# A change to a kernel

A Trainium2 kernel in raw Bass. Each change is traced through the code before it is run; then its result is given, and at the end why.

## The inputs

The reference program's inputs, by name, type and shape:

~~~text
L0_attn_x: float32 [2, 2048, 512]
L0_attn_Wq: float32 [512, 512]
L0_attn_Wkv: float32 [512, 128]
L0_attn_Wk: float32 [128, 512]
L0_attn_Wv: float32 [128, 512]
L0_attn_Wo: float32 [512, 512]
L0_ffn_gate_w: float32 [512, 32]
L0_ffn_w_gate: float32 [32, 512, 352]
L0_ffn_w_up: float32 [32, 512, 352]
L0_ffn_w_down: float32 [32, 352, 512]
L0_ffn_sw_gate: float32 [512, 704]
L0_ffn_sw_up: float32 [512, 704]
L0_ffn_sw_down: float32 [704, 512]
L1_attn_W_in: float32 [512, 1536]
L1_attn_b_in: float32 [1536]
L1_attn_W_out: float32 [512, 512]
L1_attn_b_out: float32 [512]
L1_attn_gamma: float32 [512]
L1_attn_beta: float32 [512]
L1_ffn_router_weight: float32 [8, 512]
L1_ffn_sh_gate: float32 [2048, 512]
L1_ffn_sh_up: float32 [2048, 512]
L1_ffn_sh_down: float32 [512, 2048]
L1_ffn_r_gate: float32 [256, 512]
L1_ffn_r_up: float32 [256, 512]
L1_ffn_r_down: float32 [512, 256]
~~~

## The kernel

This version passes the check below. Parts that the changes do not touch are left out, as marked.

~~~python
from contextlib import ExitStack
import concourse.bass as bass
import numpy as np
from concourse import mybir
ALU = mybir.AluOpType
ACT = mybir.ActivationFunctionType
AX = mybir.AxisListType
F32 = mybir.dt.float32
F32R = mybir.dt.float32r
I32 = mybir.dt.int32
U32 = mybir.dt.uint32
P = 128
D = 512
KC = D // P
# ... lines 15 to 18 left out
G = GT * P
GROUPS = T // G
# ... lines 21 to 27 left out
E, TOPK, NG, TOPG, EPG = 32, 6, 4, 2, 8
# ... lines 29 to 45 left out
class Env:
    pass
def mask_table():
    def row(i, own_first):
        qi = i * P + np.arange(P)[:, None]
        own_k, prev_k = i * P + np.arange(P)[None, :], (i - 1) * P + np.arange(P)[None, :]
        own = (own_k <= qi)
        prev = (qi - prev_k < WINDOW) & (prev_k >= (0 if i == 0 else PERSIST))
        pers = np.full((P, PERSIST), i > 0)
        return np.concatenate([own, pers, prev] if own_first else [prev, pers, own], 1)
    rows = [row(0, True), row(1, False), row(2, False), row(4, True)]
    return np.where(np.stack(rows), 0.0, NEG).astype(np.float32)
def scope(nc, adopted=()):
    ctx, sems = ExitStack(), list(adopted)
    def clear():
        if sems:
            nc.clear_and_free_semaphores(sems)
            nc.all_engine_barrier()
    ctx.callback(clear)
    def sem(name):
        sems.append(nc.alloc_semaphore(name))
        return sems[-1]
    sb = lambda name, shape, dt=F32: ctx.enter_context(nc.sbuf_tensor(name, shape, dt))
    ps = lambda name, shape, dt=F32: ctx.enter_context(nc.psum_tensor(name, shape, dt))
    return ctx, sb, ps, sem
def f(ap):
    return ap.bitcast(F32)
def mm3(pe, out, lhs, rhs, first, last, **kw):
    pe.matmul(out, lhs[0], rhs[1], start=first, stop=False, **kw)
    pe.matmul(out, lhs[1], rhs[0], start=False, stop=False, **kw)
    return pe.matmul(out, lhs[0], rhs[0], start=False, stop=last, **kw)
class Chain:
    def __init__(self, eng, sem, base=0):
        self.eng, self.sem, self.base, self.n = eng, sem, base, 0
    def __call__(self, ins):
        self.n += 1
        return ins.then_inc(self.sem, 1)
    def wait(self):
        self.eng.wait_ge(self.sem, self.base + self.n)
def at(ap, i):
    rest = " ".join("bcdefg"[:len(ap.shape) - 1])
    first = rest.split()[0]
    return ap[bass.ds(i, 1)].rearrange(f"a {rest} -> (a {first}) {' '.join(rest.split()[1:])}")
def rstd_chain(dve, c, mv, r, tmp):
    c(dve.reciprocal(r[:, :], r[:, :]))
    c.wait()
    c(dve.tensor_tensor(tmp[:, :], r[:, :], r[:, :], ALU.mult))
    c.wait()
    c(dve.tensor_tensor(tmp[:, :], tmp[:, :], mv, ALU.mult))
    c.wait()
    c(dve.tensor_scalar(tmp[:, :], tmp[:, :], -0.5, 1.5, ALU.mult, ALU.add))
    c.wait()
    c(dve.tensor_tensor(r[:, :], r[:, :], tmp[:, :], ALU.mult))
    c.wait()
def phase_front(nc, env):
    ctx, sb, ps, sem = scope(nc)
    RING = 6
    GE = GT * E
    x_v = env.x.rearrange("(g j p) d -> g p j d", p=P, j=GT)
    xn_v = env.xn_d[0:T, :].rearrange("(g j p) d -> g p j d", p=P, j=GT)
    v_v = env.v_d.rearrange("(g j p) d -> g p j d", p=P, j=GT)
    items = [("T", 0, j) for j in range(GT)]
    for g in range(GROUPS):
        items += [("R", g, 0), ("W", g, 0)] + [("Q", g, m) for m in range(4)]
        items += [("T", g + 1, j) for j in range(GT)] if g + 1 < GROUPS else []
        items += [("K", g, m) for m in range(4)] + [("V", g, j) for j in range(GT)]
    place = {it: n for n, it in enumerate(items)}
    on_act = [n for n, it in enumerate(items) if it[0] != "R"]
    on_dve = [n for n, it in enumerate(items) if it[0] != "V"]
    act_count = {n: i + 1 for i, n in enumerate(on_act)}
    dve_count = {n: i + 1 for i, n in enumerate(on_dve)}
    with ctx:
        x_sb = [sb(f"f_x{i}", [P, GT, D]) for i in range(2)]
        xn = [sb(f"f_xn{i}", [P, GT, D]) for i in range(2)]
        xT = [[sb(f"f_xT{i}{h}", [P, KC, G], F32R) for h in range(2)] for i in range(2)]
        q = [sb(f"f_q{i}", [P, 4, 2, G], F32R) for i in range(2)]
        k = sb("f_k", [P, 4, 2, G], F32R)
        vst = [sb(f"f_v{i}", [P, GT, NH, HD]) for i in range(2)]
        lat = [sb(f"f_lat{h}", [P, G], F32R) for h in range(2)]
        wq = [sb(f"f_wq{h}", [P, KC, D], F32R) for h in range(2)]
# ... lines 126 to 132 stand in the diff
        lgT = sb("f_lgT", [E, G])
        lc = sb("r_lc", [P, GT, NG, EPG])
        gmax = sb("r_gmax", [P, GT, NG])
        beats, ties = (sb("r_" + n, [P, GT, NG, NG]) for n in ("beats", "ties"))
        rank = sb("r_rank", [P, GT, NG])
        lower = sb("r_lower", [P, NG, NG])
        i8 = sb("r_i8", [P, GT, 8], U32)
        hot = sb("r_hot", [P, GT, TOPK, E])
        hit = sb("r_hit", [P, GT, E])
        before = sb("r_before", [P, P])
        ones = sb("r_ones", [P, P])
        spare = sb("r_spare", [IDROW, P, 2])
        zrow = env.gu_raw0[:, 0:D]
        bank = [ps(f"f_ps{i}", [P, D]) for i in range(RING)]
        psL = ps("f_psL", [P, GE])
        psC = ps("f_psC", [P, 2, GE])
        raw = xn[1][:, :, :].rearrange("p j d -> p (j d)")
        raws, at_ = {}, 0
        for n, c, w in (("wg", KC, E), ("wkv", KC, LAT), ("wk", 1, D), ("wv", 1, D)):
            raws[n] = raw[:, at_:at_ + c * w].rearrange("p (c n) -> p c n", c=c)
            at_ += c * w
        raws["wq"] = vst[1][:, :, :, :].rearrange("p j h d -> p j (h d)")
        weights = {"wg": (env.gate_w, wg), "wkv": (env.Wkv, wkv), "wq": (env.Wq, wq), "wk": (env.Wk, wk), "wv": (env.Wv, wv)}
        order = {n: i for i, n in enumerate(weights)}
        w_in = {n: sem(f"f_{n}_in") for n in weights}
        w_hi, w_split = sem("f_w_hi"), sem("f_w_split")
        built, filled = sem("f_built"), sem("f_filled")
        x_in = [sem(f"f_x_in{i}") for i in range(2)]
        normed, var_ready, root_ready = sem("f_normed"), sem("f_var_ready"), sem("f_root_ready")
        step = sem("f_step")
        full, hi_done, lo_done = sem("f_full"), sem("f_hi_done"), sem("f_lo_done")
        xn_out, xT_out, q_out, v_out = ([sem(f"f_{n}_out{i}") for i in range(2)] for n in ("xn", "xT", "q", "v"))
        k_out = sem("f_k_out")
        l_full, l_used, chosen, hits = sem("f_l_full"), sem("f_l_used"), sem("f_chosen"), sem("f_hits")
        hot_step, counted, c_used = sem("f_hot"), sem("f_counted"), sem("f_c_used")
        block = ctx.enter_context(nc.Block())
        def released(eng, n):
            if items[n][0] == "V":
                eng.wait_ge(hi_done, act_count[n])
            else:
                eng.wait_ge(lo_done, dve_count[n])
        def dest(n, h):
            kind, g, j = items[n]
            b = g % 2
            if kind == "T":
                return xT[b][h][:, :, j * P:(j + 1) * P]
            if kind == "W":
                return lat[h][:, :]
            if kind in "QK":
                return (q[b] if kind == "Q" else k)[:, j, h, :]
            return vst[b][:, j, :, :]
        def psum(n):
            src = bank[n % RING][:, :]
            kind = items[n][0]
            if kind == "T":
                return src.rearrange("p (c t) -> p c t", c=KC)
            return src.rearrange("p (h d) -> p h d", d=HD) if kind == "V" else src
        @block.sync
        def _(sp):
            def x_load(g):
                sp.dma_start(x_sb[g % 2][:, :, :], x_v[g]).then_inc(x_in[g % 2], 16)
            def w_load(n):
                src = weights[n][0]
                sp.dma_start(raws[n], src.rearrange("(c p) n -> p c n", p=P)).then_inc(w_in[n], 16)
            def normed_out(g):
                sp.wait_ge(normed, g + 1)
                sp.dma_start(xn_v[g], xn[g % 2][:, :, :]).then_inc(xn_out[g % 2], 16)
                if g + 2 < GROUPS:
                    x_load(g + 2)
            def turned_out(g):
                sp.wait_ge(lo_done, dve_count[place["T", g, GT - 1]])
                for h in range(2):
                    sp.dma_start(env.xT_d[h, g], f(xT[g % 2][h][:, :, :])).then_inc(xT_out[g % 2], 16)
            def heads_out(g, w):
                sp.wait_ge(lo_done, dve_count[place["QK"[w], g, 3]])
                for h in range(2):
                    sp.dma_start(env.qk_d[w, h, :, g * G:(g + 1) * G].rearrange("(m p) t -> p m t", p=P),
                                 f((k if w else q[g % 2])[:, :, h, :])).then_inc(k_out if w else q_out[g % 2], 16)
            def values_out(g):
                sp.wait_ge(hi_done, act_count[place["V", g, GT - 1]])
# ... lines 213 to 269 left out
                c.wait()
                c(pool.tensor_tensor(hit[:, :, :], hot[:, :, 0, :], hot[:, :, 1, :], ALU.add))
                c.wait()
                pool.tensor_tensor(hit[:, :, :], hit[:, :, :], hot[:, :, 2, :], ALU.add).then_inc(hits, 1)
        @block.scalar
        def _(act):
            def w_upper(n):
                act.wait_ge(w_in[n], 16)
                act.activation(weights[n][1][0][:, :, :], raws[n], ACT.Copy).then_inc(w_hi, 1)
            def root(g):
                act.wait_ge(var_ready, g + 1)
                act.activation(rstd[:, :], var[:, :], ACT.Sqrt).then_inc(root_ready, 1)
            def hi(kind, g, j):
                n = place[kind, g, j]
                if j == 0 and kind == "K" and g:
                    act.wait_ge(k_out, 32 * g)
                if j == 0 and g >= 2:
                    if kind == "V":
                        act.wait_ge(v_out[g % 2], 16 * (g // 2))
                    elif kind in "TQ":
                        act.wait_ge({"T": xT_out, "Q": q_out}[kind][g % 2], 32 * (g // 2))
                act.wait_ge(full, n + 1)
                act.activation(dest(n, 0), psum(n), ACT.Copy).then_inc(hi_done, 1)
            w_upper("wg")
            w_upper("wkv")
            root(0)
            w_upper("wq")
            for j in range(GT):
                hi("T", 0, j)
            w_upper("wk")
            w_upper("wv")
            for g in range(GROUPS):
                hi("W", g, 0)
                hi("Q", g, 0)
                if g + 1 < GROUPS:
                    root(g + 1)
                hi("Q", g, 1)
                hi("Q", g, 2)
                hi("Q", g, 3)
                if g + 1 < GROUPS:
                    for j in range(GT):
                        hi("T", g + 1, j)
                for m in range(4):
                    hi("K", g, m)
                for j in range(GT):
                    hi("V", g, j)
        @block.vector
        def _(dve):
            c = Chain(dve, step)
            def do(ins):
                c(ins)
                c.wait()
            def w_lower(n):
                dve.wait_ge(w_hi, order[n] + 1)
                hi_, lo_ = weights[n][1]
                dve.tensor_tensor(lo_[:, :, :], raws[n], f(hi_[:, :, :]), ALU.subtract).then_inc(w_split, 1)
            def stats(g):
                dve.wait_ge(x_in[g % 2], 16 * (g // 2 + 1))
                for j in range(GT):
                    c(dve.bn_stats(st[:, j, :], x_sb[g % 2][:, j, :]))
            def variance(g):
                c.wait()
                for j in range(GT):
                    c(dve.bn_aggr(mv[:, j, :], st[:, j, :]))
                c.wait()
                dve.tensor_scalar(var[:, :], mv[:, :, 1], EPS, None, ALU.add).then_inc(var_ready, 1)
            def normalize(g):
                b = g % 2
                dve.wait_ge(root_ready, g + 1)
                rstd_chain(dve, c, var[:, :], rstd, tmp)
                if g >= 2:
                    dve.wait_ge(xn_out[b], 16 * (g // 2))
                for j in range(GT):
                    ins = dve.tensor_scalar(xn[b][:, j, :], x_sb[b][:, j, :], mv[:, j, 0:1], rstd[:, j:j + 1],
                                            ALU.subtract, ALU.mult)
                ins.then_inc(normed, 1)
            def lo(kind, g, j):
                n = place[kind, g, j]
                dve.wait_ge(hi_done, act_count[n])
                dve.tensor_tensor(dest(n, 1), psum(n), f(dest(n, 0)), ALU.subtract).then_inc(lo_done, 1)
# ... lines 350 to 356 stand in the diff
                                    ALU.min, ALU.max))
                c.wait()
                dve.sem_inc(l_used, 1)
                do(dve.tensor_reduce(gmax[:, :, :], lc[:, :, :, :], AX.X, ALU.max))
                other = gmax[:, :, :].unsqueeze(2).to_broadcast([P, GT, NG, NG])
                own = gmax[:, :, :].unsqueeze(3).to_broadcast([P, GT, NG, NG])
                if g == 0:
                    dve.wait_ge(built, 12)
                c(dve.tensor_tensor(beats[:, :, :, :], other, own, ALU.is_gt))
                do(dve.tensor_tensor(ties[:, :, :, :], other, own, ALU.is_equal))
                do(dve.tensor_tensor(ties[:, :, :, :], ties[:, :, :, :],
                                     lower[:, :, :].unsqueeze(1).to_broadcast([P, GT, NG, NG]), ALU.mult))
                do(dve.tensor_tensor(beats[:, :, :, :], beats[:, :, :, :], ties[:, :, :, :], ALU.add))
                do(dve.tensor_reduce(rank[:, :, :], beats[:, :, :, :], AX.X, ALU.add))
                do(dve.tensor_scalar(rank[:, :, :], rank[:, :, :], TOPG - 0.5, NEG, ALU.is_gt, ALU.mult))
                do(dve.tensor_tensor(lc[:, :, :, :], lc[:, :, :, :],
                                     rank[:, :, :].unsqueeze(3).to_broadcast([P, GT, NG, EPG]), ALU.add))
            def experts_best(g):
                flat = lc[:, :, :, :].rearrange("p t g e -> p t (g e)")
                for t in range(GT):
                    c(dve.max(env.v8[:, g * GT + t, :], flat[:, t, :]))
                c.wait()
                for t in range(GT):
                    c(dve.max_index(i8[:, t, :], env.v8[:, g * GT + t, :], flat[:, t, :]))
                c.wait()
                tiles = slice(g * GT, (g + 1) * GT)
                do(dve.tensor_copy(env.i8f[:, tiles, :], i8[:, :, :]))
                if g:
                    dve.wait_ge(hits, g)
                dve.tensor_tensor(hot[:, :, :, :],
                                  env.i8f[:, tiles, 0:TOPK].unsqueeze(3).to_broadcast([P, GT, TOPK, E]),
                                  env.eid[:, :].unsqueeze(1).unsqueeze(1).to_broadcast([P, GT, TOPK, E]),
                                  ALU.is_equal).then_inc(chosen, 1)
            def counts_out(g):
                dve.wait_ge(counted, g + 1)
                dve.tensor_copy(env.pos[:, g * GT:(g + 1) * GT, :].rearrange("p t e -> p (t e)"), psC[:, 0, :])
                dve.tensor_copy(env.cnt[:, :, g * GT:(g + 1) * GT].rearrange("p e t -> p t e"),
                                psC[:, 1, :].rearrange("p (t e) -> p t e", e=E)).then_inc(c_used, 1)
            stats(0)
            variance(0)
            w_lower("wg")
            w_lower("wkv")
            normalize(0)
            w_lower("wq")
            for j in range(GT):
                lo("T", 0, j)
            w_lower("wk")
            w_lower("wv")
            for g in range(GROUPS):
                more = g + 1 < GROUPS
                logits_out(g)
                if more:
                    stats(g + 1)
                lo("W", g, 0)
                if more:
                    variance(g + 1)
                lo("Q", g, 0)
                if not more:
                    groups_best(g)
                    experts_best(g)
                if more:
                    normalize(g + 1)
                lo("Q", g, 1)
                if g:
                    counts_out(g - 1)
                lo("Q", g, 2)
                if more:
                    groups_best(g)
                lo("Q", g, 3)
                if more:
                    for j in range(GT):
                        lo("T", g + 1, j)
                    experts_best(g)
                for m in range(4):
                    lo("K", g, m)
            counts_out(GROUPS - 1)
        @block.tensor
        def _(pe):
            def out(n):
                if n >= RING:
                    released(pe, n - RING)
                return bank[n % RING]
            def turn(g):
                pe.wait_ge(normed, g + 1)
                for j in range(GT):
                    o = out(place["T", g, j])
                    for c in range(KC):
                        ins = pe.transpose(o[:, c * P:(c + 1) * P], xn[g % 2][:, j, c * P:(c + 1) * P], env.ident[:, :])
                    ins.then_inc(full, 1)
            def weights_ready(g, n):
                if g == 0:
                    pe.wait_ge(w_split, order[n] + 1)
            def logits_turned(g):
                pe.wait_ge(lo_done, dve_count[place["R", g, 0]])
                if g:
                    pe.wait_ge(l_used, g)
                for j in range(GT):
                    ins = pe.transpose(psL[:, j * E:(j + 1) * E], lgT[:, j * P:(j + 1) * P], env.ident[0:E, 0:E])
                ins.then_inc(l_full, 1)
            def count(g):
                pe.wait_ge(hits, g + 1)
                if g:
                    pe.wait_ge(c_used, g)
                rhs = hit[:, :, :].rearrange("p t e -> p (t e)")
                pe.matmul(psC[:, 0, :], before[:, :], rhs, start=True, stop=True)
                pe.matmul(psC[:, 1, :], ones[:, :], rhs, start=True, stop=True).then_inc(counted, 1)
            pe.wait_ge(built, 12)
            turn(0)
            for g in range(GROUPS):
                x2 = lambda c, t: [xT[g % 2][h][:, c, t] for h in range(2)]
                pe.wait_ge(lo_done, dve_count[place["T", g, GT - 1]])
# ... lines 468 to 474 stand in the diff
                for c in range(KC):
                    ins = mm3(pe, o[:, :], [wkv[h][:, c, :] for h in range(2)], x2(c, slice(0, G)), c == 0, c == KC - 1)
                ins.then_inc(full, 1)
                logits_turned(g)
                weights_ready(g, "wq")
                for m in range(4):
                    o = out(place["Q", g, m])
                    for c in range(KC):
                        ins = mm3(pe, o[:, :], [wq[h][:, c, m * P:(m + 1) * P] for h in range(2)],
                                  x2(c, slice(0, G)), c == 0, c == KC - 1)
                    ins.then_inc(full, 1)
                    if m == 0 and g:
                        count(g - 1)
                if g + 1 < GROUPS:
                    turn(g + 1)
                pe.wait_ge(lo_done, dve_count[place["W", g, 0]])
                weights_ready(g, "wk")
                for m in range(4):
                    o = out(place["K", g, m])
                    mm3(pe, o[:, :], [wk[h][:, 0, m * P:(m + 1) * P] for h in range(2)],
                        [lat[h][:, :] for h in range(2)], True, True).then_inc(full, 1)
                if g + 1 == GROUPS:
                    count(g)
                weights_ready(g, "wv")
                for j in range(GT):
                    o = out(place["V", g, j])
                    mm3(pe, o[:, :], [lat[h][:, j * P:(j + 1) * P] for h in range(2)],
                        [wv[h][:, 0, :] for h in range(2)], True, True).then_inc(full, 1)
def phase_attend(nc, env):
    ctx, sb, ps, sem = scope(nc)
    R = 4
    QR = 3
    N = TILES * NH
    HH = NH // 2
    GH = 4
    NGR = NH // GH
    KW = PERSIST + P
    W = 2 * P + PERSIST
    ST = 3 * HD
    LAG = 5
    SR = 3
    AHEAD = 6
    PR = 3
    TR = 10
    CH = (0, P + PERSIST)
    ON_ACT = (1, 3, 5)
    ON_DVE = tuple(p for p in range(HH) if p not in ON_ACT)
    with ctx:
        qs = [sb(f"a_q{i}", [ST, NH, P], F32R) for i in range(QR)]
        ks = sb("a_k", [ST, R, NH, KW], F32R)
        vb = [sb(f"a_v{i}", [P, NH, HD]) for i in range(R)]
        kp = sb("a_kp", [ST, B, NH, PERSIST], F32R)
        vd = sb("a_vd", [P, B, 2, HD])
        vp = [sb(f"a_vp{i}", [P, 2, HH, HD]) for i in range(B)]
        sel = sb("a_sel", [P, NGR, GH, HD])
        mask = [sb(f"a_mask{i}", [P, W]) for i in range(4)]
        rl = [sb(f"a_rl{i}", [P, P]) for i in range(2)]
        wo = [sb(f"a_wo{h}", [P, KC, D], F32R) for h in range(2)]
        place = env.i8f, env.eid, env.pos
        wraw = env.raw_gu0[:, :, :, :].rearrange("p c a m -> p (c a m)")[:, 0:KC * D].rearrange("p (c n) -> p c n", c=KC)
        k_once, v_once, mask_in, wo_in = sem("a_k_once"), sem("a_v_once"), sem("a_mask_in"), sem("a_wo_in")
        cleared, vp_low, pers_ready = sem("a_cleared"), sem("a_vp_low"), sem("a_pers_ready")
        raw_cleared = sem("a_raw_cleared")
        wo_hi, wo_split = sem("a_wo_hi"), sem("a_wo_split")
        q_in = [sem(f"a_q_in{i}") for i in range(QR)]
        kv_in = [sem(f"a_kv_in{i}") for i in range(R)]
        s_full, s_used, p_ready, pp_ready = sem("a_s_full"), sem("a_s_used"), sem("a_p_ready"), sem("a_pp_ready")
        pT_full, pT_act, pT_dve, pv_done = sem("a_pT_full"), sem("a_pT_act"), sem("a_pT_dve"), sem("a_pv_done")
        rl_ready, x_full, x_out, pers_done = sem("a_rl_ready"), sem("a_x_full"), sem("a_x_out"), sem("a_pers_done")
        spread_full, r_ready, o_ready = sem("a_spread_full"), sem("a_r_ready"), sem("a_o_ready")
        o_hi, o_split, y_full, y_ready = sem("a_o_hi"), sem("a_o_split"), sem("a_y_full"), sem("a_y_ready")
        y_out = [sem(f"a_y_out{i}") for i in range(2)]
        copied, found, slot_ready = sem("a_copied"), sem("a_found"), sem("a_slot_ready")
        scat = [sem(f"a_scat{i}") for i in range(2)]
        sums_zero = sem("a_sums_zero")
        r_step, e_out = sem("r_step"), sem("r_e_out")
        v_v = env.v_d.rearrange("(i p) n -> i p n", p=P)
        s_v = env.s_d.rearrange("(i p) n -> i p n", p=P)
        def slots(u):
            own, prev = u % R, (u - 1) % R
            return min(own, prev), max(own, prev)
        def load_keys(sp, u):
            tok = slice(u * P, (u + 1) * P)
# ... lines 558 to 561 left out
        def load_queries(sp, u):
            tok = slice(u * P, (u + 1) * P)
# ... lines 564 to 627 left out
        xT = [sb(f"a_xT{i}", [P, 3 * P]) for i in range(2)]
# ... lines 629 to 668 left out
        def bank(u, p):
# ... lines 670 to 743 left out
        def _(pe):
# ... lines 745 to 763 left out
            def turn(s):
# ... lines 765 to 770 left out
                for hh in (h - 1, h):
                    for c in range(2):
                        ins = pe.transpose(bank(u, p)[:, (2 * (hh % 2) + c) * P:(2 * (hh % 2) + c + 1) * P],
# ... lines 774 to 787 left out
            def turn_sums(u):
# ... lines 789 to 791 left out
                for i, src in enumerate((pp[0], pp[1], rl[u % 2])):
                    ins = pe.transpose(bank(u, HH)[:, i * P:(i + 1) * P], src[:, :], env.ident[:, :])
                ins.then_inc(x_full, 1)
            def pers_values(u):
                for half in range(2):
                    for g in range(2):
                        ins = pe.matmul(psO[:, 2 * half + g, :],
                                        vp[u // BT][:, half, GH * g:GH * (g + 1), :].rearrange("p h d -> p (h d)"),
                                        xT[u % 2][:, half * P:(half + 1) * P], start=False,
                                        stop=(half == 1 and g == 1), skip_group_check=True)
                ins.then_inc(pers_done, 1)
            def spread(u):
# ... lines 804 to 806 left out
                for g in range(NGR):
                    ins = pe.matmul(psR[:, g, :], sel[:, g, :, :].rearrange("p j d -> p (j d)"),
                                    xT[u % 2][:, 2 * P:3 * P], start=True, stop=True)
                ins.then_inc(spread_full, 1)
            def project(u, c):
# ... lines 812 to 815 left out
                ins = mm3(pe, psXY[:, :], [oT[h][:, c, :] for h in range(2)], [wo[h][:, c, :] for h in range(2)],
# ... lines 817 to 839 left out
        def _(act):
# ... lines 841 to 851 left out
            def copy_out(s):
                u, h = divmod(s, NH)
                p = h // 2
                if h % 2 and p in ON_ACT:
                    slot_free(act, u, p)
                    act.wait_ge(pT_full, u * HH + p + 1)
                    act.activation(pT[(u * HH + p) % TR][:, :], bank(u, p)[:, :], ACT.Copy).then_inc(pT_act, 1)
            def sums_out(u):
# ... lines 860 to 862 left out
                act.activation(xT[u % 2][:, :], bank(u, HH)[:, 0:3 * P], ACT.Copy).then_inc(x_out, 1)
# ... lines 864 to 891 left out
        def _(dve):
            def first_slots():
                c = Chain(dve, r_step)
                def do(ins):
                    c(ins)
                    c.wait()
                cnt, pos = env.cnt, env.pos
                do(dve.memset(one_row[:, :], 1.0))
                do(dve.tensor_tensor_scan(run[:, :, :].rearrange("p e t -> p (e t)"), one_row[:, :],
                                          cnt[:, :, :].rearrange("p e t -> p (e t)"), 0.0, ALU.mult, ALU.add))
                c(dve.memset(start[:, 0:1], 0.0))
                do(dve.tensor_copy(start[:, 1:E], run[:, 0:E - 1, TILES - 1]))
                do(dve.tensor_tensor(tot[:, :], run[:, :, TILES - 1], start[:, :], ALU.subtract))
                do(dve.tensor_scalar(nt_i[:, :], tot[:, :], float(P - 1), None, ALU.add))
                do(dve.tensor_scalar(nt_s[:, :], nt_i[:, :], 7, None, ALU.logical_shift_right))
                do(dve.tensor_scalar(nt[:, :], nt_s[:, :], float(MINT), None, ALU.max))
                do(dve.tensor_tensor_scan(last[:, :], one_row[:, 0:E], nt[:, :], 0.0, ALU.mult, ALU.add))
                c(dve.memset(first_f[:, 0:1], 0.0))
                c(dve.tensor_copy(first_f[:, 1:E + 1], last[:, :]))
                do(dve.tensor_scalar(first_f[:, E + 1:E + 2], last[:, E - 1:E], -3.0, None, ALU.add))
                c(dve.tensor_copy(env.first[:, 0:E + 2], first_f[:, :]))
                do(dve.tensor_scalar(base[:, :], first_f[:, 0:E], float(P), None, ALU.mult))
                do(dve.tensor_tensor(base[:, :], base[:, :], start[:, :], ALU.subtract))
                do(dve.tensor_tensor(run[:, :, :], run[:, :, :], cnt[:, :, :], ALU.subtract))
                do(dve.tensor_tensor(run[:, :, :], run[:, :, :],
                                     base[:, :].unsqueeze(2).to_broadcast([P, E, TILES]), ALU.add))
                do(dve.tensor_tensor(pos[:, :, :], pos[:, :, :], run[:, :, :].rearrange("p e t -> p t e"), ALU.add))
                do(dve.tensor_scalar(mid_i[:, :], first_f[:, E + 1:E + 2], -2.0, None, ALU.add))
                c(dve.tensor_scalar(env.first[:, E + 2:E + 3], mid_i[:, :], 1, None, ALU.logical_shift_right))
                do(dve.tensor_scalar(odd_i[:, :], mid_i[:, :], 1, None, ALU.bitwise_and))
                do(dve.tensor_scalar(env.first[:, E + 3:E + 4], odd_i[:, :], 1.0, None, ALU.add))
                dve.wait_ge(e_out, 1)
                do(dve.tensor_scalar(ex[:, :, :], ex[:, :, :], 1.0, None, ALU.add))
                do(dve.reciprocal(ex[:, :, :], ex[:, :, :]))
                do(dve.tensor_reduce(wsum[:, :], ex[:, :, :], AX.X, ALU.add))
                do(dve.reciprocal(wsum[:, :], wsum[:, :]))
                do(dve.tensor_tensor(env.wexp[:, :, :], ex[:, :, :],
# ... lines 929 to 939 left out
            def copy_out(s):
                u, h = divmod(s, NH)
                p = h // 2
                if h % 2 and p in ON_DVE:
                    slot_free(dve, u, p)
                    dve.wait_ge(pT_full, u * HH + p + 1)
                    dve.tensor_copy(pT[(u * HH + p) % TR][:, :], bank(u, p)[:, :]).then_inc(pT_dve, 1)
# ... lines 947 to 1004 left out
def phase_experts(nc, env):
    ctx, sb, ps, sem = scope(nc, (env.w0_in,))
    with ctx:
# ... lines 1008 to 1013 left out
        to = sb("e_to", [P, 1], I32)
# ... lines 1015 to 1017 left out
        xT = [sb(f"e_xT{h}", [P, KC, P], F32R) for h in range(2)]
# ... lines 1019 to 1043 left out
        def first_of(eng, e, most=MAXT, least=0):
            e = slice(e, e + 1) if isinstance(e, int) else bass.ds(e, 1)
# ... lines 1046 to 1080 left out
        def _(pool):
            pool.memset(raw_d[1][:, :, :], 0.0).then_inc(cleared, 1)
            end = first_of(pool, E + 1, MAXT - 3, E * MINT - 3)
            one = lambda i: slice(i, i + 1) if isinstance(i, int) else bass.ds(i, 1)
# ... lines 1085 to 1182 left out
        def _(pe):
# ... lines 1184 to 1190 left out
            def down(i, b):
                pe.wait_ge(hT_split, done(i))
                pe.wait_ge(y_ready, done(i - 1))
                for c in range(MC):
                    k = P if c < MC - 1 else MR
                    ins = mm3(pe, psY[:, :], [hT[h][0:k, c, :] for h in range(2)],
                              [wd[b][h][0:k, c, :] for h in range(2)], c == 0, c == MC - 1)
                ins.then_inc(y_full, 1)
            def tile(i, b, old, j, part):
# ... lines 1200 to 1214 left out
                for a, dst in ((0, psG), (1, psU)):
                    for c in range(KC):
                        ins = mm3(pe, dst[:, 0:M], [xT[h][:, c, :] for h in range(2)],
# ... lines 1218 to 1230 left out
        def _(act):
            def split(e, half, b, start, part):
                if part == 0:
                    act.wait_ge(w_in[b], 64 * (half + 1))
                if part < 2:
                    c = slice(2 * part, 2 * part + 2)
# ... lines 1237 to 1250 left out
            def tile(i, b, old, j, part):
                act.wait_ge(gu_full, done(i - 1))
                act.wait_ge(xT_full, done(i))
                act.activation(xT[0][:, :, :], psX[:, :, :], ACT.Copy).then_inc(xT_hi, 1)
# ... lines 1255 to 1268 left out
        def _(dve):
# ... lines 1270 to 1273 left out
            def split(e, half, b, start, part):
                dve.wait_ge(w_hi, 3 * e + part + 1)
                if start is None and part == 2:
                    dve.wait_ge(ids_full, 1)
                    for h in range(NIDS):
                        cols = slice(h * IDROW, (h + 1) * IDROW)
                        dve.tensor_copy(env.ids[:, cols], pt[:, h, 0, 0:IDROW]).then_inc(listed, 1)
                        dve.tensor_copy(env.wslot[:, cols], pt[:, h, 1, 0:IDROW]).then_inc(listed, 1)
                if part < 2:
                    c = slice(2 * part, 2 * part + 2)
# ... lines 1284 to 1295 left out
            def tile(i, b, old, j, part):
                dve.wait_ge(xT_hi, done(i))
                dve.tensor_tensor(xT[1][:, :, :], psX[:, :, :], f(xT[0][:, :, :]), ALU.subtract).then_inc(xT_split, 1)
# ... lines 1299 to 1311 left out
def phase_mix(nc, env):
    ctx, sb, ps, sem = scope(nc, (env.x0_in, env.gu0_in))
# ... lines 1314 to 1322 left out
    with ctx:
        wd = env.wd0
        x2 = [env.x0, [sb(f"b_x1{h}", [P, KC, G], F32R) for h in range(2)]]
# ... lines 1326 to 1328 left out
        sg = [sb(f"b_sg{i}", [P, G]) for i in range(2)]
        hv = [sb(f"b_h{i}", [P, G]) for i in range(2)]
        h2 = [[sb(f"b_hT{i}{h}", [P, G], F32R) for h in range(2)] for i in range(2)]
# ... lines 1332 to 1336 left out
        xT = [[sb(f"c_xT{i}{h}", [P, KC, P], F32R) for h in range(2)] for i in range(2)]
# ... lines 1338 to 1356 left out
        psG = ps("b_psG", [P, G])
        psU = ps("b_psU", [P, G])
# ... lines 1359 to 1404 left out
        gate_rows = lambda q: slice(SHR, 2 * SHR) if narrow(q) else slice(0, P)
# ... lines 1406 to 1418 left out
        def _(sp):
# ... lines 1420 to 1427 left out
            def late_loads():
                multiplied(sp, (GROUPS - 1) * NB - 1)
                sp.wait_ge(x_hi, GT + 2)
                for j in range(GT):
                    for h in range(2):
                        sp.dma_start(f(x2[0][h][:, :, j * P:(j + 1) * P]), env.xT1_d[h, j]).then_inc(x2_in[0], 16)
# ... lines 1434 to 1438 left out
            def x2_load(g):
                for h in range(2):
                    sp.dma_start(f(x2[g % 2][h][:, :, :]), env.xT_d[h, g]).then_inc(x2_in[g % 2], 16)
# ... lines 1442 to 1489 left out
        def _(pool):
# ... lines 1491 to 1528 left out
            for g, k, after in steps():
                for n, rel in after:
# ... lines 1531 to 1533 left out
                    if (t := tile_at(n, rel, XS + 1)) is not None:
                        pool.wait_ge(x_split, t + 1)
                        for h in range(2):
                            pool.dma_start(env.xT1_d[h, t], f(xT[t % 2][h][:, :, :])).then_inc(xT_out[t % 2], 16)
# ... lines 1538 to 1543 left out
        def _(pe):
            def gate_up(g, m, a):
# ... lines 1546 to 1557 left out
                for c in range(KC):
                    if narrow(q):
                        ins = mm3(pe, psG[:, :], [wgt_both(q % 2, h, c) for h in range(2)],
                                  [x2[g % 2][h][:, c, :] for h in range(2)], c == 0, c == KC - 1)
                    else:
                        ins = mm3(pe, (psG, psU)[a][:, :], [wgt(q % 2, h, c, a, k) for h in range(2)],
                                  [x2[g % 2][h][:, c, :] for h in range(2)], c == 0, c == KC - 1)
                ins.then_inc((g_full, u_full)[a], 1)
            def down_of(q):
# ... lines 1567 to 1571 left out
                for j in range(GT):
                    if m == 0 and g:
                        pe.wait_ge(summed, GT * (g - 1) + j + 1)
                    ins = mm3(pe, psY[j][:, :], [h2[q % 2][h][0:k, j * P:(j + 1) * P] for h in range(2)],
# ... lines 1576 to 1586 left out
            def columns(t, out, a):
                for c in range(KC):
                    ins = mm3(pe, out, [xT[t % 2][h][:, c, :] for h in range(2)],
# ... lines 1590 to 1660 left out
        def _(act):
# ... lines 1662 to 1695 left out
            def x_upper(t):
# ... lines 1697 to 1700 left out
                act.activation(xT[t % 2][0][:, :, :], psX[:, :, :], ACT.Copy).then_inc(x_hi, 1)
# ... lines 1702 to 1774 left out
        def _(dve):
# ... lines 1776 to 1849 left out
            def x_lower(t):
                dve.wait_ge(x_hi, t + 1)
                dve.tensor_tensor(xT[t % 2][1][:, :, :], psX[:, :, :], f(xT[t % 2][0][:, :, :]), ALU.subtract)\
# ... lines 1853 to 1981 left out
def phase_last(nc, env):
    ctx, sb, ps, sem = scope(nc)
# ... lines 1984 to 1988 left out
    with ctx:
        x2 = [env.x0, [sb(f"d_x1{h}", [P, KC, G], F32R) for h in range(2)]]
# ... lines 1991 to 1995 left out
        sg = [sb(f"d_sg{i}", [P, G]) for i in range(2)]
        hv = [sb(f"d_h{i}", [P, G]) for i in range(2)]
        h2 = [[sb(f"d_hT{i}{h}", [P, G], F32R) for h in range(2)] for i in range(2)]
        y = [sb(f"d_y{i}", [P, D]) for i in range(2)]
        cmb = sb("d_cmb", [P, G])
# ... lines 2001 to 2015 left out
        psG = ps("d_psG", [P, G])
        psU = ps("d_psU", [P, G])
# ... lines 2018 to 2055 left out
        bank = lambda u: psP[number[u] % 2]
# ... lines 2057 to 2069 left out
        def _(sp):
# ... lines 2071 to 2084 left out
            def x2_load(g):
                for j in range(GT):
                    for h in range(2):
                        sp.dma_start(f(x2[g % 2][h][:, :, j * P:(j + 1) * P]), env.xT1_d[h, GT * g + j])\
# ... lines 2089 to 2091 left out
            for g, k, _ in steps():
# ... lines 2093 to 2118 left out
                if k == 36:
# ... lines 2120 to 2125 left out
                    sp.dma_start(cmb[:, :], env.comb_d.rearrange("(g j) t -> g (j t)", j=GT)[g]
                                 .unsqueeze(0).to_broadcast([P, G])).then_inc(cmb_in, 16)
# ... lines 2128 to 2136 left out
        def _(pe):
            def gate_up(g, m, a):
# ... lines 2139 to 2147 left out
                for c in range(KC):
                    ins = mm3(pe, (psG, psU)[a][:, :], [gu[q % 2][h][:, c, a, :] for h in range(2)],
                              [x2[g % 2][h][:, c, :] for h in range(2)], c == 0, c == KC - 1)
                ins.then_inc((g_full, u_full)[a], 1)
            def down_of(q):
# ... lines 2153 to 2156 left out
                for j in range(GT):
                    if m == 0 and g:
                        pe.wait_ge(y_ready, GT * (g - 1) + j + 1)
                    ins = mm3(pe, psY[j][:, :], [h2[q % 2][h][:, j * P:(j + 1) * P] for h in range(2)],
# ... lines 2161 to 2165 left out
            def matrix(u):
# ... lines 2167 to 2171 left out
                for c in range(KC):
                    ins = pe.matmul(bank(u)[:, :], wqT[:, c, n * P:(n + 1) * P], aw[:, c, :], start=c == 0, stop=c == KC - 1)
                ins.then_inc(p_full, 1)
            def bias(u):
# ... lines 2176 to 2179 left out
                for c in range(KC):
                    pe.matmul(bank(u)[:, :], wqT[:, c, D:D + P], aw[:, c, :], start=c == 0, stop=False)
                pe.matmul(bank(u)[:, :], ones[:, :], bout[:, :], start=False, stop=True).then_inc(p_full, 1)
            def product(u):
# ... lines 2184 to 2188 left out
                for c in range(KC):
                    ins = mm3(pe, bank(u)[:, :], [x2[g % 2][h][:, c, j * P:(j + 1) * P] for h in range(2)],
                              [m2[h][:, c, :] for h in range(2)], c == 0, c == KC - 1)
                ins.then_inc(p_full, 1)
            for g, k, before in steps():
# ... lines 2194 to 2204 left out
                if (u := use_at(g, k, "comb")) is not None:
                    pe.wait_ge(combined, 1)
                    bank_free(u)
                    pe.transpose(bank(u)[0:TILES, 0:P], comb[:, :], env.ident[:, :]).then_inc(p_full, 1)
# ... lines 2209 to 2211 left out
        def _(act):
# ... lines 2213 to 2247 left out
            for g, k, before in steps():
# ... lines 2249 to 2262 left out
                if (u := use_at(g, k, "matrix")) is not None:
# ... lines 2264 to 2267 left out
                    act.activation(m2[0][:, n, :], bank(u)[:, :], ACT.Copy).then_inc(m_hi, 1)
# ... lines 2269 to 2274 left out
        def _(dve):
            c = Chain(dve, step)
            def do(ins):
                c(ins)
                c.wait()
# ... lines 2280 to 2287 left out
            def product(q):
# ... lines 2289 to 2294 left out
                if routed(m):
                    do(ins)
# ... lines 2297 to 2303 left out
            def similarity():
                do(dve.tensor_scalar(a[:, :, :], env.aparts[:, :, :], 0.5, 0.5, ALU.mult, ALU.add))
# ... lines 2306 to 2317 left out
            def combine():
                dve.wait_ge(exped, 1)
                do(dve.tensor_scalar(w0[:, :], e[:, :], 1.0, None, ALU.add))
                do(dve.reciprocal(w0[:, :], w0[:, :]))
                do(dve.tensor_tensor(e[:, :], e[:, :], w0[:, :], ALU.mult))
                dve.tensor_tensor(comb[:, :], e[:, :], w0[:, :], ALU.add).then_inc(combined, 1)
            def projected(u):
# ... lines 2325 to 2329 left out
                dve.scalar_tensor_tensor(res[:, j, :], bank(u)[:, :], env.stat[:, t, 2:3], cb[:, :], ALU.mult, ALU.add)\
# ... lines 2331 to 2334 left out
            def finish(t):
# ... lines 2336 to 2338 left out
                do(dve.tensor_tensor(res[:, j, :], res[:, j, :], y[j % 2][:, :], ALU.mult))
# ... lines 2340 to 2342 left out
            for g, k, before in steps():
# ... lines 2344 to 2363 left out
                if (u := use_at(g, k, "matrix")) is not None:
                    dve.wait_ge(m_hi, KC * u[1] + u[2] + 1)
                    dve.tensor_tensor(m2[1][:, u[2], :], bank(u)[:, :], f(m2[0][:, u[2], :]), ALU.subtract)\
                       .then_inc(p_used, 1)
                if (u := use_at(g, k, "bias")) is not None:
                    dve.wait_ge(p_full, number[u] + 1)
                    dve.tensor_copy(cb[:, :], bank(u)[:, :]).then_inc(p_used, 1)
                if (u := use_at(g, k, "comb")) is not None:
                    dve.wait_ge(p_full, number[u] + 1)
                    dve.tensor_copy(rows[:, :], bank(u)[0:TILES, 0:P]).then_inc(p_used, 1)
                if (u := use_at(g, k, "tile")) is not None:
                    projected(u)
def program(nc, env):
# ... lines 2377 to 2380 left out
    env.xT_d = dram("xT_d", [2, GROUPS, P, KC, G])
# ... lines 2382 to 2389 left out
    with ctx:
        sb = lambda name, shape, dt=F32: ctx.enter_context(nc.sbuf_tensor(name, shape, dt))
# ... lines 2392 to 2395 left out
        env.x0 = [sb(f"b_x0{h}", [P, KC, G], F32R) for h in range(2)]
# ... lines 2397 to 2418 left out
        with nc.sbuf_tensor("late_h", [P, EARLY, G], F32) as env.h1:
# ... lines 2420 to 2476 left out
~~~

## The check

Each version is built for the chip and then run in the instruction-level simulator with its race detector on. The run must end, and the outputs must be finite and agree with the reference within bounds. A version can fail by a data race, a semaphore race, a deadlock, NaN or inf, wrong values, a read of memory that it has not written, or a refusal by the build. The simulator fills memory that was never written with NaN and refuses most reads of bytes that still belong to an earlier tile. The race detector takes semaphore waits and drains, with what follows from them, as order. Queue order serves between TensorE's matmuls and transposes, except in the row-tile case below; on another engine it does not order a compute instruction's write after an earlier compute instruction's read, whatever the distance. It also counts as data races, when nothing orders them, two engines on one PSUM bank and 32-partition quadrant, reads included; two matmuls from different row tiles of one tiling mode into one bank and quadrant; and two Pool instructions in which different Q7 cores both read or both write the same 16 partitions, the cores being counted from each operand's start partition. A wait on an engine's compute instruction covers its earlier compute instructions. Most reads of SBUF or PSUM bytes last written under another tensor's name are refused, padding included.

## Change 1, to the kernel above

~~~diff
--- before.py
+++ after.py
@@ -126,7 +126,8 @@
         wkv = [sb(f"f_wkv{h}", [P, KC, LAT], F32R) for h in range(2)]
         wk = [sb(f"f_wk{h}", [P, 1, D], F32R) for h in range(2)]
         wv = [sb(f"f_wv{h}", [P, 1, D], F32R) for h in range(2)]
-        wg = [sb(f"f_wg{h}", [P, KC, E], F32R) for h in range(2)]
+        wgs = sb("f_wg", [P, KC, 2, E], F32R)
+        wg = [wgs[:, :, h, :] for h in range(2)]
         st = sb("f_st", [P, GT, 6])
         mv = sb("f_mv", [P, GT, 2])
         var, rstd, tmp = (sb("f_" + n, [P, GT]) for n in ("var", "rstd", "tmp"))
@@ -350,7 +351,8 @@
             def logits_out(g):
                 n = place["R", g, 0]
                 dve.wait_ge(full, n + 1)
-                dve.tensor_copy(lgT[:, :], bank[n % RING][0:E, :]).then_inc(lo_done, 1)
+                dve.tensor_tensor(lgT[:, :], bank[n % RING][0:E, :], bank[n % RING][E:2 * E, :], ALU.add)\
+                   .then_inc(lo_done, 1)
             def groups_best(g):
                 dve.wait_ge(l_full, g + 1)
                 c(dve.tensor_scalar(lc[:, :, :, :].rearrange("p t g e -> p (t g e)"), psL[:, :], SIG_ONE, SIG_ZERO,
@@ -468,7 +470,9 @@
                 weights_ready(g, "wg")
                 o = out(place["R", g, 0])
                 for c in range(KC):
-                    ins = mm3(pe, o[0:E, :], [wg[h][:, c, :] for h in range(2)], x2(c, slice(0, G)), c == 0, c == KC - 1)
+                    for h in range(2):
+                        ins = pe.matmul(o[0:2 * E, :], wgs[:, c, :, :].rearrange("p h e -> p (h e)"),
+                                        xT[g % 2][1 - h][:, c, :], start=c == 0 and h == 0, stop=c == KC - 1 and h == 1)
                 ins.then_inc(full, 1)
                 weights_ready(g, "wkv")
                 o = out(place["W", g, 0])
~~~

### Trace

1. The diff, hunk by hunk.
 - Allocation: two tensors `f_wg{h}` of [P, KC, E] become one `wgs` of [P, KC, 2, E] in F32R. `wg[h]` is now the view `wgs[:, :, h, :]`.
 - `logits_out`: a `tensor_copy` of `bank[n % RING][0:E, :]` becomes a `tensor_tensor` ADD of rows 0:E and E:2*E of that bank into `lgT`. The `lo_done` increment stays.
 - PE "R" item: 12 matmuls with a 32-row output become 8 matmuls with a 64-row output, then the same `full` increment.

2. Space. The old pair takes 2 x 4 x 32 x 4 = 1024 bytes per partition and the new tensor takes 4 x 2 x 32 x 4 = 1024 bytes. There is no growth.

3. Who writes `wgs`? `w_upper("wg")` writes `weights[n][1][0][:, :, :]`, which is `wgs[:, :, 0, :]`: 4 chunks of 32 elements at a row step of 64, matching `raws["wg"]` of [P, 4, 32]. `w_lower("wg")` waits `w_hi >= 1`, reads `f(hi_)` and writes `wgs[:, :, 1, :]`. Bitcasting F32R to F32 keeps the element size, so the strided view survives. Both halves are written in full under the name `f_wg` before `w_split` reaches 1.

4. Does PE read them in order? `weights_ready(0, "wg")` waits `w_split >= 1`; that increment follows the DVE write, which itself followed ACT's. Later groups rewrite nothing. The h and e dimensions are adjacent (step 32, then 1), so the merge to `p (h e)` gives 64 contiguous columns per chunk.

5. Matmul arithmetic. For c=0, h=0 the moving operand is `xT[g % 2][1]` (low part) with start=True. h=1 takes the high part and adds. The middle trip c=2 has both flags false; c=3, h=1 has stop=True. Rows 0:32 end as wg_hi·(x_lo + x_hi), and rows 32:64 as wg_lo·(x_lo + x_hi). Their sum is the logit, with the tiny low-low term added to the old three products. Summing the two row blocks is therefore essential to the split precision.

6. Accumulation state. The output covers 64 partitions by 512 fp32, which is one bank and quadrants 0 and 1. The first matmul starts over the same rows that the others write. No partition beyond 63 is needed. The operands have K=128 and M=64, with N=512, within a bank.

7. Bank reuse. For g=0 the R item is n=4 (if GT is 4), so no release is needed. Later `out(n)` calls `released(pe, n - RING)`, and a later user of this bank waits on `lo_done` at the R item's count. The DVE instruction that reads both row blocks carries that increment, so the added rows 32:64 are covered too. PE and DVE do not meet on either quadrant.

8. `lgT` ordering. `logits_turned(g)` waits for the same R count. Overwriting `lgT` in the next group comes after `groups_best(g)` waited on `l_full >= g + 1`, earlier on DVE, so the PE transposes had finished reading.

9. Is the new DVE operand set legal? In `dve.tensor_tensor(lgT[:, :], bank[n % RING][0:E, :], bank[n % RING][E:2 * E, :], ALU.add)` both tensor inputs are PSUM: `bank` comes from `ps(...)`. Shapes agree at [32, 512] and the output is SBUF. The Trainium skill's PSUM page states that a VectorE instruction may take at most one tensor input from PSUM; with two, the second is read as zeros with no error on the chip. Neither exception on that page (pointer scalars, the match-value pairs) applies. Every other DVE instruction printed keeps to one PSUM tensor, such as `psum(n)` with the SBUF operand `f(dest(n, 0))`.

10. What does that rule lead to? Either a builder check refuses the instruction, or the version runs. If it runs with zeros for the second operand, `lgT` loses wg_lo·x, and top-k choices or weights may drift into wrong values. If the simulator simply computes the sum, steps 3 to 8 leave a correct result. The printed lines do not show which one applies. The instruction is emitted for every g, so a build check would meet it on every schedule, before any value is compared.

11. Weighing. Layout, weights, accumulation and semaphores close. The one fault is the two-PSUM-input ADD, a certain breach of an operand rule. The forecast is a refusal by the build, with wrong values from a zeroed second operand as the next possibility.

Verdict before the run: the build refuses it (chance of passing: 12 in 100).

### Result

The version was refused by the build.

~~~text
AssertionError: tensor_tensor: in0 and in1 cannot both be in PSUM; an instruction reads at most one non-scalar input from PSUM (copy one to SBUF first)
  line 2416, in program: phase_front(nc, env)
  line 317, in phase_front: @block.vector
  line 409, in _: logits_out(g)
  line 354, in logits_out: dve.tensor_tensor(lgT[:, :], bank[n % RING][0:E, :], bank[n % RING][E:2 * E, :], ALU.add)\
~~~

## Trying a fix

Step 9 found this fault. The message's `in0` and `in1` are `bank[n % RING][0:E, :]` and `bank[n % RING][E:2 * E, :]` at line 354. One row block must pass through SBUF; `lgT` can hold it, needing no new tensor, only a `step` wait before the ADD.

~~~diff
--- before.py
+++ after.py
@@ -352,5 +352,6 @@
                 n = place["R", g, 0]
                 dve.wait_ge(full, n + 1)
-                dve.tensor_tensor(lgT[:, :], bank[n % RING][0:E, :], bank[n % RING][E:2 * E, :], ALU.add)\
+                do(dve.tensor_copy(lgT[:, :], bank[n % RING][E:2 * E, :]))
+                dve.tensor_tensor(lgT[:, :], bank[n % RING][0:E, :], lgT[:, :], ALU.add)\
                    .then_inc(lo_done, 1)
             def groups_best(g):
~~~

Each instruction now has one PSUM input, and the ADD's operands all start at partition 0. `do` orders the copy before the ADD, whose `lo_done` covers both bank reads. `l_full` still protects `lgT` from overwriting before the transposes have read it. No space is added. One extra `step` increment per group is counted by `Chain`. The main risk is a hidden refusal of the 64-row matmuls or strided `wgs`, which were built after the failing line. Chance of passing: 88 in 100.

The patched version passed the check.

The run confirms that the copy and ADD build and pass; the patched version was not run on a chip. The patch cures the fault and keeps the stacked matmul, giving up the single-instruction evacuation for a copy and a `step` wait. The forecast's "strided `wgs`, which were built after the failing line" is partly false: `w_upper("wg")` and `w_lower("wg")` were traced before it; only the matmuls' read comes later.

## Why change 1 failed

The deciding rule comes from the Trainium skill's page on PSUM: a VectorE instruction may take at most one tensor input from PSUM. Two slices of one bank still count as two inputs. Before the change, `logits_out` kept to the limit because `mm3` accumulated all three products into rows 0:E, so a `tensor_copy` with that single block as input was enough.

On a chip. The build refuses this version, so no program exists and nothing reaches a chip.

The trace in hindsight. Step 9 decided it, and its limit on PSUM inputs held. Step 10 left open whether the build refuses, zeros are read or the sum is simply computed; the result settles that the builder refuses, so the other branches were not run. Step 9's claim that "Every other DVE instruction printed keeps to one PSUM tensor" rests partly on allocations left out, such as that of `cb`.

To carry over. When a change gives a VectorE instruction a second tensor input, or moves one of its two inputs into PSUM, trace both tensor inputs to their allocations and check that at most one lies in PSUM, even when both are slices of one bank.
